# A change to a kernel

A Trainium2 kernel in raw Bass. Each change is traced through the code before it is run; then its result is given, and at the end why.

## The inputs

From the reference program:

~~~python
kernel_name = 'mk_adaln_d1_jaxref_r8_dc5eee'
_drawn_inputs = setup_inputs
def setup_inputs(seed: int=0):
    np.random.seed(seed)
    _w = jnp.asarray
    def _L0_attn_setup():
        import jax, jax.numpy as jnp
        import numpy as np
        B, S, H_DIM = (2, 256, 256)
        N_HEADS, D_HEAD = (16, 128)
        key = jax.random.key(seed)
        k1, k2, k3 = jax.random.split(key, 3)
        x = jax.random.normal(k1, (B, S, H_DIM), dtype=jnp.float32)
        w_qkv = jax.random.normal(k2, (H_DIM, 3 * N_HEADS * D_HEAD), dtype=jnp.float32) * 0.02
        w_o = jax.random.normal(k3, (N_HEADS * D_HEAD, H_DIM), dtype=jnp.float32) * 0.02
        return {'x': x, 'w_qkv': w_qkv, 'w_o': w_o}
    _L0_attn_in = _L0_attn_setup()
    def _L0_ffn_setup():
        import jax, jax.numpy as jnp
        import numpy as np
        B, L, D = (2, 128, 256)
        E, K = (8, 2)
        H, HS = (176, 352)
        key = jax.random.key(seed)
        ks = jax.random.split(key, 9)
        s = 0.02
        return {'x': jax.random.normal(ks[0], (B, L, D), dtype=jnp.float32), 'gate_w': jax.random.normal(ks[1], (E, D), dtype=jnp.float32) * s, 'w_gate': jax.random.normal(ks[2], (E, D, H), dtype=jnp.float32) * s, 'w_up': jax.random.normal(ks[3], (E, D, H), dtype=jnp.float32) * s, 'w_down': jax.random.normal(ks[4], (E, H, D), dtype=jnp.float32) * s, 'shgate_w': jax.random.normal(ks[5], (D,), dtype=jnp.float32) * s, 'shw_gate': jax.random.normal(ks[6], (D, HS), dtype=jnp.float32) * s, 'shw_up': jax.random.normal(ks[7], (D, HS), dtype=jnp.float32) * s, 'shw_down': jax.random.normal(ks[8], (HS, D), dtype=jnp.float32) * s}
    _L0_ffn_in = _L0_ffn_setup()
    _L0_c = _w((lambda *s: np.random.randn(*s).astype(np.float32) * 0.05)(8, 256))
    _L0_wmod = _w((lambda *s: np.random.randn(*s).astype(np.float32) * 0.05)(256, 6 * 256) * 256 ** (-0.5))
    _d = {'L0_attn_x': _L0_attn_in['x'], 'L0_attn_w_qkv': _L0_attn_in['w_qkv'], 'L0_attn_w_o': _L0_attn_in['w_o'], 'L0_ffn_gate_w': _L0_ffn_in['gate_w'], 'L0_ffn_w_gate': _L0_ffn_in['w_gate'], 'L0_ffn_w_up': _L0_ffn_in['w_up'], 'L0_ffn_w_down': _L0_ffn_in['w_down'], 'L0_ffn_shgate_w': _L0_ffn_in['shgate_w'], 'L0_ffn_shw_gate': _L0_ffn_in['shw_gate'], 'L0_ffn_shw_up': _L0_ffn_in['shw_up'], 'L0_ffn_shw_down': _L0_ffn_in['shw_down'], 'L0_c': _L0_c, 'L0_wmod': _L0_wmod}
    _x0 = _d['L0_attn_x']
    _d['L0_attn_x'] = jax.random.normal(jax.random.fold_in(jax.random.key(seed), 1), (8, 256, 256), dtype=_x0.dtype)
    del _x0
    return _d
def setup_inputs(seed=0):
    import zlib
    import numpy as np
    out = dict(_drawn_inputs(seed))
    spreads = {}
    factors = {'L0_ffn_gate_w': 8.0,
     'L0_ffn_w_gate': 8.0,
     'L0_ffn_w_up': 8.0,
     'L0_ffn_w_down': 8.0,
     'L0_ffn_shgate_w': 8.0,
     'L0_ffn_shw_gate': 8.0,
     'L0_ffn_shw_up': 8.0,
     'L0_ffn_shw_down': 8.0}
    for name, (base, spread) in spreads.items():
        noise = np.random.default_rng([zlib.crc32(name.encode()), seed]).standard_normal(out[name].shape)
        drawn = base * np.exp(spread * noise) if base else spread * noise
        out[name] = jnp.asarray(drawn.astype(out[name].dtype))
    for name, factor in factors.items():
        out[name] = (out[name] * factor).astype(out[name].dtype)
    return out
~~~

## The kernel

This version passes the check below. Parts that the changes do not touch are left out, as marked.

~~~python
from contextlib import ExitStack
import concourse.bass as bass
from concourse import mybir
P = 128
ALU = mybir.AluOpType
ACT = mybir.ActivationFunctionType
F32 = mybir.dt.float32
I32 = mybir.dt.int32
F32R = mybir.dt.float32r
AX_X = mybir.AxisListType.X
LN_EPS = 1e-5
NEWTON = 3
LN_LINKS = 5 + 3 * NEWTON
GATE_MIN = 0.25
SA, CA, GA, SB, CB, GB = range(6)
def adaln_block(nc, x, w_qkv, w_o, gate_w, w_gate, w_up, w_down, shgate_w, shw_gate, shw_up,
                shw_down, cond, wmod, ident_in, spread_in, order_in, out):
    B, S, D = x.shape
    HD = w_o.shape[0]
    DH = P
    NH = HD // DH
    DC = D // P
    TT = S // P
# ... lines 24 to 32 left out
    SCALE = float(DH) ** -0.5
    G = E + 1
    GP = G + G % 2
    UNITS = B * NH
# ... lines 37 to 40 left out
    with ctx:
# ... lines 42 to 47 left out
        mod = sb(keep, "mod", [P, 6, DC, B + 1])
        x1 = sb(keep, "x1", [P, B * TT, D])
        wraw = sb(keep, "wraw", [P, SLOTS, 4 * D])
        wq_hi = sb(early, "wq_hi", [P, NH, 3, DC, DH], F32R)
        wq_lo = sb(early, "wq_lo", [P, NH, 3, DC, DH], F32R)
        wo_hi = sb(early, "wo_hi", [P, NH, D], F32R)
        wo_lo = sb(early, "wo_lo", [P, NH, D], F32R)
        qk_hi = sb(early, "qk_hi", [P, 2, 2, S], F32R)
        qk_lo = sb(early, "qk_lo", [P, 2, 2, S], F32R)
        h_hi = sb(early, "h_hi", [P, DC, 2 * S], F32R)
        h_lo = sb(early, "h_lo", [P, DC, 2 * S], F32R)
        h_next = sb(early, "h_next", [P, DC, S])
        x_ln = sb(early, "x_ln", [P, TT, D])
        xn = sb(early, "xn", [P, TT, D])
        x_res = sb(early, "x_res", [P, TT, D])
        probs = sb(early, "probs", [P, 2, TT, S])
        psum_half = sb(early, "psum_half", [P, 2, S])
        psum = sb(early, "psum", [P, 2, S])
        psum_hi = sb(early, "psum_hi", [P, 2, S], F32R)
        psum_lo = sb(early, "psum_lo", [P, 2, S], F32R)
        ones = sb(early, "ones", [P, P], F32R)
        qsum = sb(early, "qsum", [P, 2, S])
        vals = sb(early, "vals", [P, 2, S])
        o_hi = sb(early, "o_hi", [P, 2, S], F32R)
        o_lo = sb(early, "o_lo", [P, 2, S], F32R)
        yT = sb(early, "yT", [P, DC, S])
        stats = sb(early, "stats", [P, TT, 6])
        mv = sb(early, "mv", [P, TT, 2])
        rstd = sb(early, "rstd", [P, TT])
        rtmp = sb(early, "rtmp", [P, TT])
        smax = sb(early, "smax", [P, 2, TT])
        nmax = sb(early, "nmax", [P, 2, TT])
        rsum = sb(early, "rsum", [P, 2, TT])
        rinv = sb(early, "rinv", [P, 2, TT])
        early.close()
        wmod_sb = x1[:].rearrange("p a b -> p (a b)")[:, 0:DC * 6 * D].rearrange("p (c n) -> p c n", c=DC)
        c_sb = wraw[0:B, SLOTS - 1, 0:D]
        cT = wraw[:, SLOTS - 1, D:D + DC * B].rearrange("p (c b) -> p c b", c=DC)
        cTs = wraw[:, SLOTS - 1, 2 * D:2 * D + DC * B].rearrange("p (c b) -> p c b", c=DC)
        mtmp = wraw[:, SLOTS - 1, 3 * D:3 * D + 2 * DC * B].rearrange("p (a c b) -> p a c b", a=2, c=DC)
# ... lines 88 to 97 left out
        h2_hi = sb(late, "h2_hi", [P, DC, B * S], F32R)
        h2_lo = sb(late, "h2_lo", [P, DC, B * S], F32R)
# ... lines 100 to 107 left out
        combT = sb(late, "combT", [2 * G, B * S], F32R)
# ... lines 109 to 139 left out
        bank = [ctx.enter_context(nc.psum_tensor(f"bank{i}", [P, 512], F32)) for i in range(8)]
        qk_ps = [bank[i][:].rearrange("p (a s) -> p a s", a=2) for i in (0, 1)]
        s_ps = [bank[i][:].rearrange("p (t s) -> p t s", t=TT) for i in (2, 3)]
        v_ps = [bank[i][:].rearrange("p (a s) -> p a s", a=2) for i in (4, 5)]
        acc = bank[6][:].rearrange("p (c s) -> p c s", c=DC)
        tr = bank[7][:].rearrange("p (c s) -> p c s", c=2)
# ... lines 146 to 152 left out
        mod_ready = sem("mod_ready")
        x_in = sem("x_in")
        xres_in = sem("xres_in")
        w_in = [sem(f"w_in{i}") for i in range(SLOTS)]
        w_hi_done = sem("w_hi_done")
        w_lo_done = sem("w_lo_done")
        ln_chain = sem("ln_chain")
        xn_done = sem("xn_done")
# ... lines 161 to 163 left out
        h_lo_done = sem("h_lo_done")
        qk_made = sem("qk_made")
        qk_hi_done = sem("qk_hi_done")
        qk_lo_done = sem("qk_lo_done")
        v_made = sem("v_made")
        s_made = sem("s_made")
        smax_done = sem("smax_done")
        nmax_done = sem("nmax_done")
        exp_done = sem("exp_done")
        rinv_done = sem("rinv_done")
        half_done = sem("half_done")
        psum_done = sem("psum_done")
        psum_hi_done = sem("psum_hi_done")
        psum_lo_done = sem("psum_lo_done")
        ones_done = sem("ones_done")
        qsum_done = sem("qsum_done")
        vals_done = sem("vals_done")
        o_hi_done = sem("o_hi_done")
        o_lo_done = sem("o_lo_done")
        wo_done = sem("wo_done")
        y_done = sem("y_done")
        y_tr = sem("y_tr")
        x1_done = sem("x1_done")
# ... lines 187 to 215 left out
        fu_done = sem("fu_done")
        fc_done = sem("fc_done")
        f_hi_done = sem("f_hi_done")
        f_lo_done = sem("f_lo_done")
        d_made = sem("d_made")
        y2_done = sem("y2_done")
        y2_tr = sem("y2_tr")
        x2_done = sem("x2_done")
        out_done = sem("out_done")
        def f32(ap):
            return ap.bitcast(F32)
        x_v = x.rearrange("b (t p) d -> b p t d", p=P)
        out_v = out.rearrange("b (t p) d -> p (b t) d", p=P)
# ... lines 229 to 235 stand in the diff
            sp.dma_start(ident[:], ident_in).then_inc(cst_in, 16)
            sp.dma_start(c_sb, cond).then_inc(cst_in, 16)
            wmod_v = wmod.rearrange("(c p) n -> p c n", p=P)
            sp.dma_start(wmod_sb[:, :, 0:2 * D], wmod_v[:, :, 0:2 * D]).then_inc(wmod_in[0], 16)
            sp.dma_start(x_ln[:], x_v[0]).then_inc(x_in, 16)
            def head_weights(h):
                if h >= SLOTS:
                    sp.wait_ge(w_lo_done, h - SLOTS + 1)
                if h == SLOTS - 1:
                    sp.wait_ge(mod_ready, 1)
                slot = wraw[:, h % SLOTS, :]
                dst = slot[:, 0:3 * D].rearrange("p (a c d) -> p a c d", a=3, c=DC)
                for a in range(3):
                    sp.dma_start(dst[:, a], wqkv_v[h][:, a]).then_inc(w_in[h % SLOTS], 16)
                sp.dma_start(slot[:, 3 * D:4 * D], wo_v[h]).then_inc(w_in[h % SLOTS], 16)
            head_weights(0)
            head_weights(1)
            sp.dma_start(wmod_sb[:, :, 2 * D:6 * D], wmod_v[:, :, 2 * D:6 * D]).then_inc(wmod_in[1], 16)
            sp.dma_start(x_res[:], x_v[0]).then_inc(xres_in, 16)
            for h in range(2, NH):
                head_weights(h)
                if h == SLOTS:
                    sp.wait_ge(xn_done, 1)
                    sp.dma_start(x_ln[:], x_v[1]).then_inc(x_in, 16)
            sp.wait_ge(w_lo_done, NH)
            sp.dma_start(draw[:, 0:FE, :], w_down.rearrange("e h d -> (e h) d").rearrange(
                "(j p) d -> p j d", p=P)).then_inc(dw_in, 16)
            full = HS // P
            sp.dma_start(draw[:, FE:FE + full, :], shw_down[0:full * P, :].rearrange(
# ... lines 265 to 278 stand in the diff
                for c in range(DC):
                    sp.dma_start(raw[:, c, 0:E * H].rearrange("p (e h) -> p e h", e=E),
                                 w[:, c * P:(c + 1) * P, :].rearrange("e p h -> p e h")).then_inc(fw_in, 16)
                sp.dma_start(raw[:, :, E * H:NF], shw.rearrange("(c p) h -> p c h", p=P)).then_inc(fw_in, 16)
            sp.wait_ge(x1_done, B)
            sp.dma_start(gw_sb[0:E, :], gate_w).then_inc(small_in, 16)
            sp.dma_start(gw_sb[E:G, :], shgate_w.rearrange("(a d) -> a d", a=1)).then_inc(small_in, 16)
            sp.dma_start(order, order_in.rearrange("p (t e) -> p t e", t=TPT)).then_inc(rank_in, 16)
            for q in range(0, FT * P, NT):
                n = min(NT, FT * P - q)
                if q:
                    sp.wait_ge(spread_done, q // NT)
                sp.dma_start(spread_raw[:, 0:n], spread_in[:, q:q + n]).then_inc(piece_in, 16)
            with sp.Fori(0, TILES) as t:
                sp.wait_ge(x2_done, t + 1)
                sp.dma_start(out_v[:, bass.ds(t * TPT, TPT), :], x2[:]).then_inc(out_done, 16)
            sp.wait_ge(out_done, 16 * TILES)
        @block.tensor
        def _(pe):
            def three(dst, lhs, rhs, start, stop, skip=False):
                n = len(lhs)
                for k in range(n):
                    for m, (i, j) in enumerate(((0, 0), (1, 0), (0, 1))):
                        mm = nc.tensor.matmul(dst, lhs[k][i], rhs[k][j], start=start and k == 0 and m == 0,
                                              stop=stop and k == n - 1 and m == 2, skip_group_check=skip)
                return mm
            pe.wait_ge(cst_in, 32)
            for c in range(DC):
                mm = nc.tensor.transpose(bank[0][:, c * B:(c + 1) * B], c_sb[:, c * P:(c + 1) * P], ident[0:B, 0:B])
            mm.then_inc(c_tr, 1)
            pe.wait_ge(c_silu, 1)
            mps = bank[1][:, 0:MODS * B].rearrange("p (m b) -> p m b", m=MODS)
            for part, (a, z) in enumerate(((0, 2 * DC), (2 * DC, MODS))):
                pe.wait_ge(wmod_in[part], 16)
                for m in range(a, z):
                    for c in range(DC):
                        mm = nc.tensor.matmul(mps[:, m, :] if part == 0 else bank[5][:, m * B:(m + 1) * B],
                                              wmod_sb[:, c, m * P:(m + 1) * P], cTs[:, c, :],
                                              start=c == 0, stop=c == DC - 1)
                mm.then_inc(mod_made, 1)
            def x_transposes(b):
                pe.wait_ge(xn_done, b + 1)
                if not isinstance(b, int) or b >= 2:
                    pe.wait_ge(x1_done, b - 1)
                for c in range(DC):
                    for t in range(TT):
                        mm = nc.tensor.transpose(tr[:, c, t * P:(t + 1) * P], xn[:, t, c * P:(c + 1) * P], ident[:])
                mm.then_inc(xn_tr, 1)
            def y_transposes(b):
                pe.wait_ge(y_done, b + 1)
                pe.wait_ge(hn_done, min(b + 2, B) if isinstance(b, int) else b + 2)
                for t in range(TT):
# ... lines 331 to 395 stand in the diff
                step(0, h)
            with pe.Fori(1, B) as b:
                for h in range(NH):
                    step(b, h)
            for h in range(STEP_YT + 1):
                step(B, h)
            tra, trb = (bank[i][:].rearrange("p (c s) -> p c s", c=2) for i in (5, 6))
            acc2 = [bank[3], bank[4]]
            pe.wait_ge(small_in, 32)
            pe.wait_ge(x1_done, B)
            for c in range(DC):
                mm = nc.tensor.transpose(bank[7][:, c * GP:c * GP + G], gw_sb[:, c * P:(c + 1) * P], ident[0:G, 0:G])
            mm.then_inc(gw_tr, 1)
            def rows_transposes(g):
# ... lines 410 to 412 left out
                for c in range(DC):
                    for t in range(TPT):
                        mm = nc.tensor.transpose((bank[5], bank[6])[c][:, t * P:(t + 1) * P],
                                                 xn2[:, t, c * P:(c + 1) * P], ident[:])
                mm.then_inc(xn2_tr, 1)
            def logits(g):
# ... lines 419 to 423 left out
                for t in range(TPT):
                    q = slice((g * TPT + t) * P, (g * TPT + t + 1) * P)
                    mm = three(bank[7][:, t * GP:(t + 1) * GP],
                               [(h2_hi[:, c, q], h2_lo[:, c, q]) for c in range(DC)],
                               [(gw_hi[:, c, :], gw_lo[:, c, :]) for c in range(DC)], True, True)
                mm.then_inc(lg_made, 1)
            def comb_transposes(g):
                pe.wait_ge(comb_done, g + 1)
                for t in range(TPT):
                    mm = nc.tensor.transpose(bank[7][0:2 * G, t * P:(t + 1) * P], comb2[:, t, :], ident[:])
                mm.then_inc(comb_tr, 1)
            def features(t, j, first):
                i = t * FT + j
                n = rows_of[j]
                f = slice(j * P, j * P + n)
                rhs = [(h2_hi[:, c, bass.ds(t * NT, NT)], h2_lo[:, c, bass.ds(t * NT, NT)]) for c in range(DC)]
# ... lines 440 to 445 left out
                three(bank[0][0:n, :], [(g_hi[:, c, f], g_lo[:, c, f]) for c in range(DC)], rhs,
# ... lines 447 to 453 left out
                three(bank[1][0:n, :], [(u_hi[:, c, f], u_lo[:, c, f]) for c in range(DC)], rhs,
                      True, True).then_inc(u_made, 1)
                nc.tensor.matmul(bank[2][0:n, :], spread[:, f], combT[:, bass.ds(t * NT, NT)],
                                 start=True, stop=True).then_inc(c_made, 1)
            def down(t, j, first, i):
# ... lines 459 to 462 left out
                if j == 0 and not (isinstance(t, int) and t == 0):
                    pe.wait_ge(y2_done, t)
                for c in range(DC):
                    q = slice(c * P, (c + 1) * P)
                    mm = three(acc2[c][:], [(d_hi[0:n, j, q], d_lo[0:n, j, q])],
                               [(f_hi[0:n, j % 2, :], f_lo[0:n, j % 2, :])], j == 0, j == FT - 1, skip=True)
                mm.then_inc(d_made, 1)
            def out_transposes(t):
                pe.wait_ge(y2_done, t + 1)
                if not (isinstance(t, int) and t == 0):
                    pe.wait_ge(x2_done, t)
                for k in range(TPT):
                    for c in range(DC):
                        mm = nc.tensor.transpose((tra, trb)[k // 2][:, k % 2, c * P:(c + 1) * P],
                                                 y2T[:, c, k * P:(k + 1) * P], ident[:])
                mm.then_inc(y2_tr, 1)
# ... lines 479 to 499 left out
                        down(t, j - 1, False, t * FT + j - 1)
                    if j == 2:
                        out_transposes(t - 1)
            down(TILES - 1, FT - 1, False, TILES * FT - 1)
            out_transposes(TILES - 1)
        @block.scalar
        def _(act):
            act.wait_ge(c_tr, 1)
            nc.scalar.activation(cTs, bank[0][:, 0:DC * B].rearrange("p (c b) -> p c b", c=DC),
                                 ACT.Silu).then_inc(c_silu, 1)
            def copy(dst, src):
                return nc.scalar.activation(dst, src, ACT.Copy)
            def split_head(h):
                act.wait_ge(w_in[h % SLOTS], 64 * (h // SLOTS + 1))
# ... lines 514 to 558 stand in the diff
            for h in range(NH):
                step(0, h)
# ... lines 561 to 567 stand in the diff
                if j == 0:
                    act.wait_ge(dw_in, 48)
                copy(d_hi[0:n, j, :], draw[0:n, j, :]).then_inc(d_hi_done, 1)
            def split_features(j):
                f = slice(j * P, j * P + rows_of[j])
                if j == 0:
                    act.wait_ge(fw_in, 96)
                copy(g_hi[:, :, f], graw[:, :, f])
                copy(u_hi[:, :, f], uraw[:, :, f]).then_inc(gu_hi_done, 1)
            def rows2_hi(g):
                act.wait_ge(h2_done, g + 1)
                copy(h2_hi[:, :, g * NT:(g + 1) * NT], h2[:]).then_inc(h2_hi_done, 1)
            def gates_exp(g):
                act.wait_ge(gate_sub, g + 1)
                nc.scalar.activation(pe_[:, :, 0:G], pe_[:, :, 0:G], ACT.Exp).then_inc(gate_exp, 1)
            def comb_out(g):
                act.wait_ge(comb_tr, g + 1)
                copy(combT[:, g * NT:(g + 1) * NT], bank[7][0:2 * G, 0:NT]).then_inc(combT_done, 1)
            def product_hi(i, j, first):
# ... lines 587 to 591 left out
                copy(f_hi[0:n, j % 2, :], fu[0:n, r, :]).then_inc(f_hi_done, 1)
# ... lines 593 to 598 left out
            act.wait_ge(x1_done, B)
            pieces = -(-FT * P // NT)
            for k in range(pieces):
                act.wait_ge(piece_in, 16 * (k + 1))
                q, n = k * NT, min(NT, FT * P - k * NT)
                copy(spread[:, q:q + n], spread_raw[:, 0:n]).then_inc(spread_done, 1)
# ... lines 605 to 633 left out
        def _(dve):
            def lo(dst, src, hi):
                return nc.vector.tensor_tensor(dst, src, f32(hi), ALU.subtract)
# ... lines 637 to 648 left out
            def deviation(link, v, y, t):
                ts, stt = nc.vector.tensor_scalar, nc.vector.scalar_tensor_tensor
                link(ts(v, v, LN_EPS, None, ALU.add))
                link(ts(t.bitcast(I32), v.bitcast(I32), 1, None, ALU.arith_shift_right))
                link(ts(y.bitcast(I32), t.bitcast(I32), -1.0, float(0x5F3759DF), ALU.mult, ALU.add))
                for _ in range(NEWTON):
                    link(stt(t, y, -0.5, y, ALU.mult, ALU.mult))
                    link(nc.vector.tensor_tensor(t, t, v, ALU.mult))
                    link(stt(y, t, 1.5, y, ALU.add, ALU.mult))
            link(mod_chain, nc.vector.memset(mod[:], 0.0))
            def gate(k, src):
                sgn, mag = mtmp[:, 0], mtmp[:, 1]
                link(mod_chain, nc.vector.tensor_scalar(sgn, src, 0.0, 2.0, ALU.is_ge, ALU.mult))
                link(mod_chain, nc.vector.tensor_scalar(sgn, sgn, -1.0, None, ALU.add))
                link(mod_chain, nc.vector.tensor_tensor(mag, sgn, src, ALU.mult))
                link(mod_chain, nc.vector.tensor_scalar(mag, mag, GATE_MIN, None, ALU.max))
                link(mod_chain, nc.vector.tensor_tensor(mod[:, k, :, 0:B], sgn, mag, ALU.mult))
            dve.wait_ge(c_tr, 1)
            def normalise(b):
                link = counted(ln_chain, LN_LINKS * b)
                dve.wait_ge(x_in, 16 * (b + 1))
                for t in range(TT):
                    st = nc.vector.bn_stats(stats[:, t, :], x_ln[:, t, :])
                link(st)
                nc.vector.memset(rtmp[:], 0.0)
                for t in range(TT):
# ... lines 675 to 677 left out
                if not isinstance(b, int) or b:
                    dve.wait_ge(xn_tr, b)
                for t in range(TT):
                    st = nc.vector.tensor_scalar(xn[:, t, :], x_ln[:, t, :], mv[:, t, 0:1], rstd[:, t:t + 1],
                                                 ALU.subtract, ALU.mult)
                st.then_inc(xn_done, 1)
            def modulate(b):
                dve.wait_ge(xn_tr, b + 1)
                q = bass.ds((b % 2) * S, S)
                for c in range(DC):
                    args = (tr[:, c, :], mod[:, CA, c, bass.ds(b, 1)], mod[:, SA, c, bass.ds(b, 1)])
                    nc.vector.tensor_scalar(h_next[:, c, :], *args, ALU.mult, ALU.add)
                    if c == 0 and (not isinstance(b, int) or b >= 2):
                        dve.wait_ge(v_made, (b - 1) * NH)
                    m = nc.vector.tensor_scalar(h_hi[:, c, q], *args, ALU.mult, ALU.add)
                m.then_inc(hn_done, 1)
                dve.wait_ge(hn_done, b + 1)
                lo(h_lo[:, :, q], h_next[:], h_hi[:, :, q]).then_inc(h_lo_done, 1)
            normalise(0)
            dve.wait_ge(mod_made, 1)
            mps = bank[1][:, 0:MODS * B].rearrange("p (k c b) -> p k c b", k=6, c=DC)
            link(mod_chain, nc.vector.tensor_copy(mod[:, SA, :, 0:B], mps[:, SA]))
            link(mod_chain, nc.vector.tensor_scalar(mod[:, CA, :, 0:B], mps[:, CA], 1.0, None, ALU.add))
            modulate(0)
            nc.vector.tensor_scalar(ones[:], ident[:], 0.0, 1.0, ALU.mult, ALU.add).then_inc(ones_done, 1)
            dve.wait_ge(mod_made, 2)
            mps2 = bank[5][:, 0:MODS * B].rearrange("p (k c b) -> p k c b", k=6, c=DC)
            link(mod_chain, nc.vector.tensor_copy(mod[:, SB, :, 0:B], mps2[:, SB]))
            link(mod_chain, nc.vector.tensor_scalar(mod[:, CB, :, 0:B], mps2[:, CB], 1.0, None, ALU.add))
# ... lines 707 to 766 stand in the diff
                for h in range(NH):
                    step(b, h)
            for h in range(STEP_X1 + 1):
                step(B, h)
            def normalise2(g):
                rows = x1[:, g * TPT:(g + 1) * TPT, :]
                for t in range(TPT):
                    st = nc.vector.bn_stats(stats2[:, t, :], rows[:, t, :])
                link(ln2_chain, st)
                for t in range(TPT):
                    st = nc.vector.bn_aggr(mv2[:, t, :], stats2[:, t, :])
                link(ln2_chain, st)
                deviation(lambda ins: link(ln2_chain, ins), mv2[:, :, 1], rstd2, rtmp2)
                if g:
                    dve.wait_ge(xn2_tr, g)
                for t in range(TPT):
                    st = nc.vector.tensor_scalar(xn2[:, t, :], rows[:, t, :], mv2[:, t, 0:1],
                                                 rstd2[:, t:t + 1], ALU.subtract, ALU.mult)
                st.then_inc(xn2_done, 1)
            def modulate2(g):
# ... lines 787 to 789 left out
                for c in range(DC):
                    for k in range(BPT):
                        b, q = g * BPT + k, slice(k * S, (k + 1) * S)
                        m = nc.vector.tensor_scalar(h2[:, c, q], bank[5 + c][:, q], mod[:, CB, c, b:b + 1],
                                                    mod[:, SB, c, b:b + 1], ALU.mult, ALU.add)
                m.then_inc(h2_done, 1)
                dve.wait_ge(h2_hi_done, g + 1)
                q = slice(g * NT, (g + 1) * NT)
                lo(h2_lo[:, :, q], h2[:], h2_hi[:, :, q]).then_inc(h2_lo_done, 1)
            def wide(ap, n=E):
                return ap.unsqueeze(2).to_broadcast([P, TPT, n])
            def expert_weights(g):
# ... lines 802 to 804 left out
                link(gate_chain, red(m1, logit[:, :, 0:E], AX_X, ALU.max))
                link(gate_chain, tt(pe_[:, :, 0:E], logit[:, :, 0:E], wide(m1), ALU.subtract))
                ts(pe_[:, :, E:G], logit[:, :, E:G], -1.0, None, ALU.mult).then_inc(gate_sub, 1)
                dve.wait_ge(gate_exp, g + 1)
                link(gate_chain, red(rr, pe_[:, :, 0:E], AX_X, ALU.add))
                link(gate_chain, nc.vector.reciprocal(rr, rr))
                link(gate_chain, tt(pr, pe_[:, :, 0:E], wide(rr), ALU.mult))
                def largest(src, m, sel):
                    link(gate_chain, red(m, src, AX_X, ALU.max))
                    link(gate_chain, tt(sel, src, wide(m), ALU.is_equal))
                    link(gate_chain, tt(sel, sel, order, ALU.mult))
                    link(gate_chain, red(kk, sel, AX_X, ALU.max))
# ... lines 817 to 820 left out
                link(gate_chain, nc.vector.scalar_tensor_tensor(tmp8, sel1, -2.0, pr, ALU.mult, ALU.add))
                largest(tmp8, m2, sel2)
                link(gate_chain, tt(rr, m1, m2, ALU.add))
                link(gate_chain, nc.vector.reciprocal(rr, rr))
                link(gate_chain, tt(sel1, sel1, sel2, ALU.add))
                link(gate_chain, tt(sel1, sel1, pr, ALU.mult))
                link(gate_chain, tt(comb[:, :, 0:E], sel1, wide(rr), ALU.mult))
                link(gate_chain, ts(m1, pe_[:, :, E], 1.0, None, ALU.add))
                link(gate_chain, nc.vector.reciprocal(comb[:, :, E], m1))
# ... lines 830 to 835 left out
            def product_lo(i, j):
# ... lines 837 to 839 left out
                lo(f_lo[0:n, j % 2, :], fu[0:n, r, :], f_hi[0:n, j % 2, :]).then_inc(f_lo_done, 1)
            def product(i, j, first):
# ... lines 842 to 847 left out
                nc.vector.tensor_tensor(fu[0:n, r, :], fs[0:n, :], bank[1][0:n, :], ALU.mult).then_inc(fu_done, 1)
                dve.wait_ge(fu_done, i + 1)
                dve.wait_ge(c_made, i + 1)
                nc.vector.tensor_tensor(fu[0:n, r, :], fu[0:n, r, :], bank[2][0:n, :], ALU.mult).then_inc(fc_done, 1)
            def scaled_output(t):
                dve.wait_ge(d_made, (t + 1) * FT)
                if not (isinstance(t, int) and t == 0):
                    dve.wait_ge(y2_tr, t)
                for c in range(DC):
                    for k in range(BPT):
                        q = slice(k * S, (k + 1) * S)
                        m = nc.vector.tensor_scalar(y2T[:, c, q], bank[3 + c][:, q],
                                                    mod[:, GB, c, bass.ds(BPT * t + k, 1)], None, ALU.mult)
                m.then_inc(y2_done, 1)
            def residual(t):
                dve.wait_ge(y2_tr, t + 1)
                if not (isinstance(t, int) and t == 0):
                    dve.wait_ge(out_done, 16 * t)
                for k in range(2):
                    src = bank[5 + k][:].rearrange("p (c s) -> p c s", c=2)
                    m = nc.vector.tensor_tensor(x2[:, 2 * k:2 * k + 2, :], x1[:, bass.ds(t * TPT + 2 * k, 2), :],
                                                src, ALU.add)
                m.then_inc(x2_done, 1)
            dve.wait_ge(x1_done, B)
# ... lines 872 to 877 left out
            lo(gw_lo[:], gwT, gw_hi[:]).then_inc(gw_done, 1)
# ... lines 879 to 907 left out
        def _(pool):
            def split_head(h):
                pool.wait_ge(w_hi_done, h + 1)
                raw = wraw[:, h % SLOTS, :]
                nc.gpsimd.tensor_tensor(wq_lo[:, h].rearrange("p a c d -> p (a c d)"), raw[:, 0:3 * D],
                                        f32(wq_hi[:, h].rearrange("p a c d -> p (a c d)")), ALU.subtract)
                nc.gpsimd.tensor_tensor(wo_lo[:, h, :], raw[:, 3 * D:4 * D], f32(wo_hi[:, h, :]),
                                        ALU.subtract).then_inc(w_lo_done, 1)
            def psum_lo_part(i, r):
                pool.wait_ge(psum_hi_done, i + 1)
                nc.gpsimd.tensor_tensor(psum_lo[:, r, :], psum[:, r, :], f32(psum_hi[:, r, :]),
                                        ALU.subtract).then_inc(psum_lo_done, 1)
            for h in range(3):
                split_head(h)
            for h in range(NH):
                if h + 3 < NH:
                    split_head(h + 3)
                psum_lo_part(h, h % 2)
            with pool.Fori(1, B) as b:
                for h in range(NH):
                    psum_lo_part(b * NH + h, h % 2)
            for j in range(FT):
                n = rows_of[j]
                f = slice(j * P, j * P + n)
# ... lines 932 to 963 left out
~~~

## The check

Each version is built for the chip and then run in the instruction-level simulator with its race detector on. The run must end, and the outputs must be finite and agree with the reference within bounds. A version can fail by a data race, a semaphore race, a deadlock, NaN or inf, wrong values, a read of memory that it has not written, or a refusal by the build. The simulator fills memory that was never written with NaN and refuses most reads of bytes that still belong to an earlier tile. The race detector takes semaphore waits and drains, with what follows from them, as order. Queue order serves between TensorE's matmuls and transposes, except in the row-tile case below; on another engine it does not order a compute instruction's write after an earlier compute instruction's read, whatever the distance. It also counts as data races, when nothing orders them, two engines on one PSUM bank and 32-partition quadrant, reads included; two matmuls from different row tiles of one tiling mode into one bank and quadrant; and two Pool instructions in which different Q7 cores both read or both write the same 16 partitions, the cores being counted from each operand's start partition. A wait on an engine's compute instruction covers its earlier compute instructions. Most reads of SBUF or PSUM bytes last written under another tensor's name are refused, padding included.

## Change 1, to the kernel above

~~~diff
--- before.py
+++ after.py
@@ -229,7 +229,16 @@
         wqkv_v = w_qkv.rearrange("(c p) (a h d) -> h p a c d", p=P, a=3, h=NH)
         wo_v = w_o.rearrange("(h p) n -> h p n", p=P)
         MODS = 6 * DC
-        STEP_Y, STEP_YT, STEP_X1, STEP_LN, STEP_XT, STEP_HN = 3, 5, 6, 7, 10, 11
+        LAG = dict(scores=1, smax=1, exp=2, qsum_p=3, v=4, qsum=5, vals=5, split=6, wo=7)
+        STEP_Y = LAG["wo"]
+        STEP_LN, STEP_YT, STEP_X1, STEP_XT, STEP_HN = STEP_Y + 1, STEP_Y + 2, STEP_Y + 3, STEP_Y + 4, STEP_Y + 5
+        def turn(b, h, lag, stage):
+            bb, g = (b, h - lag) if h >= lag else (b - 1, h - lag + NH)
+            if not isinstance(b, int) or (0 <= bb < B):
+                stage(bb, g, bb * NH + g)
+        def wait(eng, s, value):
+            if not isinstance(value, int) or value > 0:
+                eng.wait_ge(s, value)
         block = ctx.enter_context(nc.Block())
         @block.sync
         def _(sp):
@@ -265,14 +274,14 @@
                 "(j p) d -> p j d", p=P)).then_inc(dw_in, 16)
             sp.dma_start(draw[0:HS - full * P, FE + full, :], shw_down[full * P:HS, :]).then_inc(dw_in, 16)
             with sp.Fori(1, B - 1) as b:
+                sp.wait_ge(xn_done, b + 1)
+                sp.dma_start(x_ln[:], x_v[b + 1]).then_inc(x_in, 16)
                 sp.wait_ge(x1_done, b)
                 sp.dma_start(x_res[:], x_v[b]).then_inc(xres_in, 16)
-                sp.wait_ge(xn_done, b + 1)
-                sp.dma_start(x_ln[:], x_v[b + 1]).then_inc(x_in, 16)
+            sp.wait_ge(xn_done, B)
+            sp.dma_start(x_ln[:], x_v[B - 1]).then_inc(x_in, 16)
             sp.wait_ge(x1_done, B - 1)
             sp.dma_start(x_res[:], x_v[B - 1]).then_inc(xres_in, 16)
-            sp.wait_ge(xn_done, B)
-            sp.dma_start(x_ln[:], x_v[B - 1]).then_inc(x_in, 16)
             sp.wait_ge(qk_made, UNITS)
             sp.wait_ge(v_made, UNITS)
             for raw, w, shw in ((graw, w_gate, shw_gate), (uraw, w_up, shw_up)):
@@ -331,65 +340,59 @@
                     for c in range(DC):
                         mm = nc.tensor.transpose(tr[:, t, c * P:(c + 1) * P], yT[:, c, t * P:(t + 1) * P], ident[:])
                 mm.then_inc(y_tr, 1)
+            def queries_keys(b, g, u):
+                if isinstance(b, int) and b == 0:
+                    pe.wait_ge(w_lo_done, g + 1)
+                if g == 0:
+                    pe.wait_ge(h_lo_done, b + 1)
+                wait(pe, qk_lo_done, u - 1)
+                for a in range(2):
+                    mm = three(qk_ps[g % 2][:, a, :],
+                               [(wq_hi[:, g, a, c, :], wq_lo[:, g, a, c, :]) for c in range(DC)],
+                               act_rows(b), True, True)
+                mm.then_inc(qk_made, 1)
+            def act_rows(b):
+                q = bass.ds((b % 2) * S, S)
+                return [(h_hi[:, c, q], h_lo[:, c, q]) for c in range(DC)]
+            def scores(b, g, u):
+                r = g % 2
+                pe.wait_ge(qk_lo_done, u + 1)
+                wait(pe, exp_done, u - 1)
+                for t in range(TT):
+                    q = slice(t * P, (t + 1) * P)
+                    mm = three(s_ps[r][:, t, :], [(qk_hi[:, r, 0, q], qk_lo[:, r, 0, q])],
+                               [(qk_hi[:, r, 1, :], qk_lo[:, r, 1, :])], True, True)
+                mm.then_inc(s_made, 1)
+            def values(b, g, u):
+                r = g % 2
+                if isinstance(b, int) and u == 0:
+                    pe.wait_ge(mod_ready, 1)
+                    pe.wait_ge(ones_done, 1)
+                wait(pe, vals_done, u - 1)
+                three(v_ps[r][:, 0, :], [(wq_hi[:, g, 2, c, :], wq_lo[:, g, 2, c, :]) for c in range(DC)],
+                      act_rows(b), True, True)
+                pe.wait_ge(psum_lo_done, u + 1)
+                nc.tensor.matmul(v_ps[r][:, 1, :], ones[:], psum_hi[:, r, :], start=True, stop=False)
+                nc.tensor.matmul(v_ps[r][:, 1, :], ones[:], psum_lo[:, r, :], start=False,
+                                 stop=True).then_inc(v_made, 1)
+            def project(b, g, u):
+                if g == 0:
+                    wait(pe, y_done, b)
+                pe.wait_ge(o_lo_done, u + 1)
+                for c in range(DC):
+                    f = slice(c * P, (c + 1) * P)
+                    mm = three(acc[:, c, :], [(wo_hi[:, g, f], wo_lo[:, g, f])],
+                               [(o_hi[:, g % 2, :], o_lo[:, g % 2, :])], g == 0 and c == 0,
+                               g == NH - 1 and c == DC - 1, skip=True)
+                mm.then_inc(wo_done, 1)
             def step(b, h):
-                i = b * NH + h
-                first = isinstance(b, int)
-                new = not first or i < UNITS
-                def has(lag):
-                    return not first or 0 <= i - lag < UNITS
-                def act_rows(lag):
-                    bb = b if h >= lag else b - 1
-                    q = bass.ds((bb % 2) * S, S)
-                    return [(h_hi[:, c, q], h_lo[:, c, q]) for c in range(DC)]
-                if new:
-                    if first:
-                        pe.wait_ge(w_lo_done, h + 1)
-                    if h == 0:
-                        pe.wait_ge(h_lo_done, b + 1)
-                    if not first or i >= 2:
-                        pe.wait_ge(qk_lo_done, i - 1)
-                    for a in range(2):
-                        mm = three(qk_ps[h % 2][:, a, :],
-                                   [(wq_hi[:, h, a, c, :], wq_lo[:, h, a, c, :]) for c in range(DC)],
-                                   act_rows(0), True, True)
-                    mm.then_inc(qk_made, 1)
-                if has(1):
-                    r = (h - 1) % 2
-                    pe.wait_ge(qk_lo_done, i)
-                    if not first or i >= 3:
-                        pe.wait_ge(exp_done, i - 2)
-                    for t in range(TT):
-                        q = slice(t * P, (t + 1) * P)
-                        mm = three(s_ps[r][:, t, :], [(qk_hi[:, r, 0, q], qk_lo[:, r, 0, q])],
-                                   [(qk_hi[:, r, 1, :], qk_lo[:, r, 1, :])], True, True)
-                    mm.then_inc(s_made, 1)
-                if has(3):
-                    g = (h - 3) % NH
-                    if g == 0 and (not first or b >= 1):
-                        pe.wait_ge(y_done, b)
-                    pe.wait_ge(o_lo_done, i - 2)
-                    for c in range(DC):
-                        f = slice(c * P, (c + 1) * P)
-                        mm = three(acc[:, c, :], [(wo_hi[:, g, f], wo_lo[:, g, f])],
-                                   [(o_hi[:, g % 2, :], o_lo[:, g % 2, :])], g == 0 and c == 0,
-                                   g == NH - 1 and c == DC - 1, skip=True)
-                    mm.then_inc(wo_done, 1)
-                if has(2):
-                    g, r = (h - 2) % NH, h % 2
-                    if not first or i >= 4:
-                        pe.wait_ge(vals_done, i - 3)
-                    if first and i == 2:
-                        pe.wait_ge(mod_ready, 1)
-                        pe.wait_ge(ones_done, 1)
-                    three(v_ps[r][:, 0, :], [(wq_hi[:, g, 2, c, :], wq_lo[:, g, 2, c, :]) for c in range(DC)],
-                          act_rows(2), True, True)
-                    pe.wait_ge(psum_lo_done, i - 1)
-                    nc.tensor.matmul(v_ps[r][:, 1, :], ones[:], psum_hi[:, r, :], start=True, stop=False)
-                    nc.tensor.matmul(v_ps[r][:, 1, :], ones[:], psum_lo[:, r, :], start=False,
-                                     stop=True).then_inc(v_made, 1)
-                if new and h == STEP_XT:
+                turn(b, h, 0, queries_keys)
+                turn(b, h, LAG["scores"], scores)
+                turn(b, h, LAG["wo"], project)
+                turn(b, h, LAG["v"], values)
+                if h == STEP_XT and not (isinstance(b, int) and b == B):
                     x_transposes(b + 1)
-                if (not first or b >= 1) and h == STEP_YT:
+                if h == STEP_YT and not (isinstance(b, int) and b == 0):
                     y_transposes(b - 1)
             x_transposes(0)
             for h in range(NH):
@@ -514,45 +517,39 @@
                 raw = wraw[:, h % SLOTS, :]
                 copy(wq_hi[:, h].rearrange("p a c d -> p (a c d)"), raw[:, 0:3 * D])
                 copy(wo_hi[:, h, :], raw[:, 3 * D:4 * D]).then_inc(w_hi_done, 1)
+            def split_qk(b, g, u):
+                act.wait_ge(qk_made, u + 1)
+                wait(act, s_made, u - 1)
+                copy(qk_hi[:, g % 2], qk_ps[g % 2]).then_inc(qk_hi_done, 1)
+            def exponentials(b, g, u):
+                r = g % 2
+                wait(act, psum_done, u - 1)
+                act.wait_ge(nmax_done, u + 1)
+                for t in range(TT):
+                    e = nc.scalar.activation(probs[:, r, t, :], s_ps[r][:, t, :], ACT.Exp,
+                                             bias=nmax[:, r, t:t + 1], scale=SCALE,
+                                             accum_out=rsum[:, r, t:t + 1])
+                e.then_inc(exp_done, 1)
+            def split_psum(b, g, u):
+                wait(act, v_made, u - 1)
+                act.wait_ge(psum_done, u + 1)
+                copy(psum_hi[:, g % 2, :], psum[:, g % 2, :]).then_inc(psum_hi_done, 1)
+            def query_sums(b, g, u):
+                wait(act, vals_done, u - 1)
+                act.wait_ge(v_made, u + 1)
+                copy(qsum[:, g % 2, :], v_ps[g % 2][:, 1, :]).then_inc(qsum_done, 1)
+            def split_values(b, g, u):
+                wait(act, wo_done, u - 1)
+                act.wait_ge(vals_done, u + 1)
+                copy(o_hi[:, g % 2, :], vals[:, g % 2, :]).then_inc(o_hi_done, 1)
             def step(b, h):
-                i = b * NH + h
-                first = isinstance(b, int)
-                new = not first or i < UNITS
-                r3 = (h - 3) % 2
-                def has(lag):
-                    return not first or 0 <= i - lag < UNITS
-                if first and b == 0 and h + 3 < NH:
+                if isinstance(b, int) and b == 0 and h + 3 < NH:
                     split_head(h + 3)
-                if has(3):
-                    if not first or i >= 5:
-                        act.wait_ge(vals_done, i - 4)
-                    act.wait_ge(v_made, i - 2)
-                    copy(qsum[:, r3, :], v_ps[r3][:, 1, :]).then_inc(qsum_done, 1)
-                if new:
-                    act.wait_ge(qk_made, i + 1)
-                    if not first or i >= 2:
-                        act.wait_ge(s_made, i - 1)
-                    copy(qk_hi[:, h % 2], qk_ps[h % 2]).then_inc(qk_hi_done, 1)
-                if has(1):
-                    r = (h - 1) % 2
-                    if not first or i >= 3:
-                        act.wait_ge(psum_done, i - 2)
-                    act.wait_ge(nmax_done, i)
-                    for t in range(TT):
-                        e = nc.scalar.activation(probs[:, r, t, :], s_ps[r][:, t, :], ACT.Exp,
-                                                 bias=nmax[:, r, t:t + 1], scale=SCALE,
-                                                 accum_out=rsum[:, r, t:t + 1])
-                    e.then_inc(exp_done, 1)
-                if has(3):
-                    act.wait_ge(vals_done, i - 2)
-                    if not first or i >= 5:
-                        act.wait_ge(wo_done, i - 4)
-                    copy(o_hi[:, r3 % 2, :], vals[:, r3 % 2, :]).then_inc(o_hi_done, 1)
-                if has(1):
-                    act.wait_ge(psum_done, i)
-                    if not first or i >= 3:
-                        act.wait_ge(v_made, i - 2)
-                    copy(psum_hi[:, r, :], psum[:, r, :]).then_inc(psum_hi_done, 1)
+                turn(b, h, LAG["qsum"], query_sums)
+                turn(b, h, LAG["split"], split_values)
+                turn(b, h, LAG["exp"], exponentials)
+                turn(b, h, 0, split_qk)
+                turn(b, h, LAG["qsum_p"], split_psum)
             split_head(0)
             split_head(1)
             split_head(2)
@@ -561,7 +558,7 @@
             with act.Fori(1, B) as b:
                 for h in range(NH):
                     step(b, h)
-            for h in range(3):
+            for h in range(LAG["wo"]):
                 step(B, h)
             def split_down(j):
                 n = rows_of[j]
@@ -707,60 +704,68 @@
             gate(GA, mps2[:, GA])
             gate(GB, mps2[:, GB])
             nc.vector.memset(mtmp[:, 0, 0, 0:1], 0.0).then_inc(mod_ready, 1)
+            def split_qk(b, g, u):
+                dve.wait_ge(qk_hi_done, u + 1)
+                lo(qk_lo[:, g % 2], qk_ps[g % 2], qk_hi[:, g % 2]).then_inc(qk_lo_done, 1)
+            def row_max(b, g, u):
+                r = g % 2
+                dve.wait_ge(s_made, u + 1)
+                nc.vector.tensor_reduce(smax[:, r, :], s_ps[r], AX_X, ALU.max).then_inc(smax_done, 1)
+                dve.wait_ge(smax_done, u + 1)
+                nc.vector.tensor_scalar(nmax[:, r, :], smax[:, r, :], -SCALE, None, ALU.mult).then_inc(nmax_done, 1)
+            def row_inverse(b, g, u):
+                dve.wait_ge(exp_done, u + 1)
+                nc.vector.reciprocal(rinv[:, g % 2, :], rsum[:, g % 2, :]).then_inc(rinv_done, 1)
+            def half_sum(b, g, u):
+                r = g % 2
+                dve.wait_ge(rinv_done, u + 1)
+                nc.vector.tensor_scalar(psum_half[:, r, :], probs[:, r, 0, :], rinv[:, r, 0:1], None,
+                                        ALU.mult).then_inc(half_done, 1)
+            def full_sum(b, g, u):
+                r = g % 2
+                wait(dve, psum_lo_done, u - 1)
+                dve.wait_ge(half_done, u + 1)
+                nc.vector.scalar_tensor_tensor(psum[:, r, :], probs[:, r, 1, :], rinv[:, r, 1:2],
+                                               psum_half[:, r, :], ALU.mult, ALU.add).then_inc(psum_done, 1)
+            def times_v(b, g, u):
+                r = g % 2
+                wait(dve, o_lo_done, u - 1)
+                dve.wait_ge(qsum_done, u + 1)
+                nc.vector.tensor_tensor(vals[:, r, :], v_ps[r][:, 0, :], qsum[:, r, :],
+                                        ALU.mult).then_inc(vals_done, 1)
+            def split_values(b, g, u):
+                r = g % 2
+                dve.wait_ge(o_hi_done, u + 1)
+                lo(o_lo[:, r, :], vals[:, r, :], o_hi[:, r, :]).then_inc(o_lo_done, 1)
+            def gated_output(b):
+                dve.wait_ge(wo_done, (b + 1) * NH)
+                wait(dve, y_tr, b)
+                for c in range(DC):
+                    m = nc.vector.tensor_scalar(yT[:, c, :], acc[:, c, :], mod[:, GA, c, bass.ds(b, 1)],
+                                                None, ALU.mult)
+                m.then_inc(y_done, 1)
+            def residual1(b):
+                dve.wait_ge(y_tr, b + 1)
+                dve.wait_ge(xres_in, 16 * (b + 1))
+                nc.vector.tensor_tensor(x1[:, bass.ds(TT * b, TT), :], x_res[:], tr, ALU.add).then_inc(x1_done, 1)
             def step(b, h):
-                i = b * NH + h
-                first = isinstance(b, int)
-                new = not first or i < UNITS
-                def has(lag):
-                    return not first or 0 <= i - lag < UNITS
-                if new:
-                    dve.wait_ge(qk_hi_done, i + 1)
-                    lo(qk_lo[:, h % 2], qk_ps[h % 2], qk_hi[:, h % 2]).then_inc(qk_lo_done, 1)
-                r = (h - 1) % 2
-                if has(1):
-                    dve.wait_ge(s_made, i)
-                    nc.vector.tensor_reduce(smax[:, r, :], s_ps[r], AX_X, ALU.max).then_inc(smax_done, 1)
-                    dve.wait_ge(smax_done, i)
-                    nc.vector.tensor_scalar(nmax[:, r, :], smax[:, r, :], -SCALE, None,
-                                            ALU.mult).then_inc(nmax_done, 1)
-                if has(3):
-                    r3 = (h - 3) % 2
-                    if not first or i >= 5:
-                        dve.wait_ge(o_lo_done, i - 4)
-                    dve.wait_ge(qsum_done, i - 2)
-                    nc.vector.tensor_tensor(vals[:, r3, :], v_ps[r3][:, 0, :], qsum[:, r3, :],
-                                            ALU.mult).then_inc(vals_done, 1)
-                if (not first or b >= 1) and h == STEP_Y:
-                    dve.wait_ge(wo_done, b * NH)
-                    if not first or b >= 2:
-                        dve.wait_ge(y_tr, b - 1)
-                    for c in range(DC):
-                        m = nc.vector.tensor_scalar(yT[:, c, :], acc[:, c, :], mod[:, GA, c, bass.ds(b - 1, 1)],
-                                                    None, ALU.mult)
-                    m.then_inc(y_done, 1)
-                if (not first or b >= 1) and h == STEP_X1:
-                    dve.wait_ge(y_tr, b)
-                    dve.wait_ge(xres_in, 16 * b)
-                    nc.vector.tensor_tensor(x1[:, bass.ds(TT * (b - 1), TT), :], x_res[:], tr,
-                                            ALU.add).then_inc(x1_done, 1)
-                if new and h == STEP_LN:
+                last = isinstance(b, int) and b == B
+                some = not (isinstance(b, int) and b == 0)
+                if some and h == STEP_Y:
+                    gated_output(b - 1)
+                turn(b, h, LAG["qsum_p"], row_inverse)
+                turn(b, h, LAG["vals"], times_v)
+                turn(b, h, LAG["qsum_p"], half_sum)
+                turn(b, h, LAG["split"], split_values)
+                turn(b, h, LAG["qsum_p"], full_sum)
+                turn(b, h, LAG["smax"], row_max)
+                turn(b, h, 0, split_qk)
+                if some and h == STEP_X1:
+                    residual1(b - 1)
+                if not last and h == STEP_LN:
                     normalise(b + 1)
-                if new and h == STEP_HN:
+                if not last and h == STEP_HN:
                     modulate(b + 1)
-                if has(1):
-                    dve.wait_ge(exp_done, i)
-                    nc.vector.reciprocal(rinv[:, r, :], rsum[:, r, :]).then_inc(rinv_done, 1)
-                    dve.wait_ge(rinv_done, i)
-                    nc.vector.tensor_scalar(psum_half[:, r, :], probs[:, r, 0, :], rinv[:, r, 0:1], None,
-                                            ALU.mult).then_inc(half_done, 1)
-                    if not first or i >= 3:
-                        dve.wait_ge(psum_lo_done, i - 2)
-                    dve.wait_ge(half_done, i)
-                    nc.vector.scalar_tensor_tensor(psum[:, r, :], probs[:, r, 1, :], rinv[:, r, 1:2],
-                                                   psum_half[:, r, :], ALU.mult, ALU.add).then_inc(psum_done, 1)
-                if has(3):
-                    dve.wait_ge(o_hi_done, i - 2)
-                    lo(o_lo[:, r3, :], vals[:, r3, :], o_hi[:, r3, :]).then_inc(o_lo_done, 1)
             for h in range(NH):
                 step(0, h)
             with dve.Fori(1, B) as b:
~~~

### Trace

1. The hunks, in order (NH=16, B=8, UNITS=128).
 - Setup: a `LAG` table. STEP_Y=7, STEP_LN=8, STEP_YT=9, STEP_X1=10, STEP_XT=11, STEP_HN=12. Helpers `turn` and `wait`.
 - SP: `x_ln` (after `xn_done`) now loads before `x_res` (after `x1_done`), in the loop and in the tail.
 - PE: stages at lags 0 (queries_keys), 1 (scores), 7 (project), 4 (values). Banks 0-6.
 - ACT: lags 5 (qsum), 6 (o_hi), 2 (exp), 0 (qk_hi), 3 (psum_hi). The tail becomes 7 steps.
 - DVE: gated_output, then lags 3, 5, 3, 6, 3, 1, 0, then residual1, normalise, modulate.
 - Pool is unchanged. No shape or allocation changes.

2. `turn` on its edges. Static b=0, h=2, lag 4 gives bb=-1, skipped. Loop b=1, h=2, lag 4 gives bb=0, g=14, u=14. Static b=8, h=6, lag 7 gives bb=7, g=15, u=127; h=7 gives bb=8, skipped. The last units fall at tail steps 3 (values), 4 (qsum, vals), 5 (split) and 6 (project). ACT runs h=0..6, PE h=0..9 and DVE h=0..10, so every unit runs once on each engine. `wait` drops only static values of 0 or less. The one symbolic value that can be zero is `y_tr` at b=1, a wait already met.

3. Can the new order cycle? With s as the global step, PE step s waits for `qk_lo` of s-2 and s-1, `exp` of s-3 (ACT step s-1), `o_lo` of s-7 (DVE s-1), `vals` of s-6 (DVE s-1), and `psum_lo` of s-4 (Pool, after ACT s-1). PE step s therefore needs only ACT and DVE steps up to s-1.
 ACT step s needs, in order: `v_made` of s-5 (PE s-1); `vals` of s-6 (DVE s-1) and `wo_done` of s-8 (PE s-1); `nmax` of s-2 and `psum_done` of s-4 (DVE s-1); `qk_made` of s (PE s); then `psum_done` of s-3 from DVE step s.
 DVE step s reaches full_sum after `exp` of s-3 (ACT s-1), `qsum` of s-5 and `o_hi` of s-6. The last two are the first two stages of ACT step s. Its row_max and split_qk come later and need PE s and ACT's qk copy, which precedes ACT's psum copy. No cycle.

4. Does Pool's fixed program stall the weights? It runs `split_head(h+3)` and then `psum_lo_part(h)`. Head k comes after part k-4, whose psum_hi is at ACT step k-1. PE first needs head k at step k, so that holds.
 ACT step s begins with `split_head(s+3)`. That needs SP's reload of the slot, `w_lo_done` for head s+3-SLOTS, hence Pool part s-1-SLOTS, hence ACT step s+2-SLOTS. This has to be at most s-1, so SLOTS must be at least 3. The value is not printed.
 With SLOTS=2, though, `head_weights(1)` would wait for `mod_ready` before the second `wmod` DMA is issued. `mod_ready` needs `mod_made` 2, which needs that DMA, so the passing kernel would hang. SLOTS=1 would hang the same way at head 0. SLOTS is at least 3 and the chain holds.

5. SP against the new LN position. DVE's normalise(2) is at (1,8) and waits `x_in` 48; residual1(0) is at (1,10). SP at b=1 waits `xn_done` 2 (normalise(1), at (0,8)), loads x_v[2], then waits `x1_done` 1. The load precedes the blocking wait; the old order would have stalled here, the new one does not. Middle, b=4: `xn_done` 5 from (3,8), then `x1_done` 4 from (4,10). Last: `xn_done` 8 from (6,8) and the dummy load, which brings `x_in` to 144 for normalise(8) at (7,8). Then `x1_done` 7 from (7,10) and x_res[7], `xres_in` 128, for residual1(7) at (8,10). Each load on a semaphore is issued only after a consumer has waited for the previous one, so counts from two flights cannot mix.

6. Bank 7 (`tr`). In batch b the sequence is y_transposes(b-1) at PE 9, residual1 at DVE 10, x_transposes(b+1) at PE 11 after `x1_done` b, and modulate(b+1) at DVE 12 after `xn_tr` b+2. The next y_transposes waits `hn_done` b+2. For the final y_transposes(7), min() asks `hn_done` for only 8 while modulate(8) also reads `tr`. Is that read ordered? It also waits `y_done` 8, issued at DVE (8,7), after DVE's own `dve.wait_ge(hn_done, b + 1)` with b=8. Ordered. For static b=0, x_transposes(1) follows PE's `h_lo_done` 1 wait, after modulate(0).

7. Bank 6. gated_output(b-1) at (b,7) waits `wo_done` 16b; its last project is at PE (b,6). `project` with g==0 at (b,7) waits `y_done` b before its start matmul writes the bank. That output heads DVE step (b,7) and needs nothing later from PE. `yT` reuse waits `y_tr` b-1. Closed.

8. h slots. modulate(b+1) at (b,12) overwrites the half used by batch b-1 after `v_made` 16b. The last such values is at PE (b,3), and the earlier queries_keys precede it in PE order. values takes its half from bb, so (b,0..3) reads (b-1)%2, still intact. The new half is first read at (b+1,0) behind `h_lo_done` b+2.

9. Two-deep buffers, unit u against u-2, where DVE and ACT queue order gives no write-after-read.
 - `qk_ps`: PE waits `qk_lo_done` u-1. `qk_hi`: ACT waits `s_made` u-1; `qk_lo` inherits it through `qk_hi_done`.
 - `s_ps`: `exp_done` u-1 covers ACT, and through `nmax_done` DVE's reduce. `smax` and `nmax` are reached through `s_made` and the same chain.
 - `probs`, `rsum`: ACT waits `psum_done` u-1. `rinv` and `psum_half` are written behind `exp_done` u+1, which carries that wait.
 - `psum`: `psum_lo_done` u-1 covers Pool and, through `psum_hi_done`, ACT. `psum_hi`: `v_made` u-1, which includes PE's wait on `psum_lo_done`. Pool inherits it for `psum_lo`.
 - `v_ps`: `vals_done` u-1, after the qsum copy. `qsum`: `vals_done` u-1. `vals`: `o_lo_done` u-1. `o_hi`: `wo_done` u-1, and `o_lo` through `o_hi_done`.
 Each lag pair stays inside two slots because each writer waits. PSUM readers of one bank run in series: ACT then DVE on qk_ps and v_ps, DVE then ACT on s_ps. No pair shares a bank and quadrant unordered.

10. Read-after-write inside DVE. half_sum waits `rinv_done`, full_sum `half_done`, nmax `smax_done`; the vals subtract waits `o_hi_done`, which follows `vals_done`. The times_v placed between row_inverse and half_sum touches neither `rinv` nor `psum_half`.

11. Start-up banks. Bank 1 held modulation results, read by DVE before modulate(0), and PE waits `h_lo_done` 1. Bank 5 is first overwritten by values u=1, after u=0 waited `mod_ready` and `ones_done`.

12. Late memory over early. SP's graw/uraw loads follow `v_made` 128. At that point project is done only to unit 124, where the old order guaranteed 126; unit 127 was outstanding in both, so `wo_hi`/`wo_lo` head 15 and one `o` slot were already live. The placements are left out. ACT's late work starts after o_hi of unit 127 and behind `act.wait_ge(x1_done, B)`, the same guarantees as before.

13. Weighing. No fault appears in the printed lines. The riskiest new access is normalise(b+1), now ahead of residual1, closed by SP's moved `sp.wait_ge(xn_done, b + 1)` load. Next is Pool's lagging psum part, closed by SLOTS being at least 3. The residue is the unseen overlay in step 12. The forecast is a pass.

Verdict before the run: it passes the check (chance of passing: 88 in 100).

### Result

The version passed the check.

## Why change 1 passed

A near version deadlocked:

~~~text
DeadlockException: Deadlock detected!
simulate(): machine quiescent with 9 timeline(s) still parked — deadlock:
  Core 0: DVE waits for SP, SP waits for DVE.
  The program has branches, so an instruction said to be still to come may never run.
  Core 0: DVE is stuck at I-3989 (BNStats, kernel.py:668): x_in (Sem109) is 32 and must be >= 48. SP I-159 (DMACopy, kernel.py:280) would add 16, but comes 4 instructions after I-5328, where SP is stuck; 1 more instruction would add to it.
[cut]
~~~

From that version to this one:

~~~diff
--- before.py
+++ after.py
@@ -275,12 +275,12 @@
             sp.dma_start(draw[0:HS - full * P, FE + full, :], shw_down[full * P:HS, :]).then_inc(dw_in, 16)
             with sp.Fori(1, B - 1) as b:
+                sp.wait_ge(xn_done, b + 1)
+                sp.dma_start(x_ln[:], x_v[b + 1]).then_inc(x_in, 16)
                 sp.wait_ge(x1_done, b)
                 sp.dma_start(x_res[:], x_v[b]).then_inc(xres_in, 16)
-                sp.wait_ge(xn_done, b + 1)
-                sp.dma_start(x_ln[:], x_v[b + 1]).then_inc(x_in, 16)
+            sp.wait_ge(xn_done, B)
+            sp.dma_start(x_ln[:], x_v[B - 1]).then_inc(x_in, 16)
             sp.wait_ge(x1_done, B - 1)
             sp.dma_start(x_res[:], x_v[B - 1]).then_inc(xres_in, 16)
-            sp.wait_ge(xn_done, B)
-            sp.dma_start(x_ln[:], x_v[B - 1]).then_inc(x_in, 16)
             sp.wait_ge(qk_made, UNITS)
             sp.wait_ge(v_made, UNITS)
~~~

The order can most easily break between SP's two loads. The change moves `normalise(b + 1)` to `STEP_LN`, 8, ahead of `residual1(b - 1)` at `STEP_X1`, 10. In loop pass b=1, DVE waits `x_in` 48 for normalise(2) before it can raise `x1_done` to 1. SP waits `xn_done` 2, already raised by normalise(1) at step (0,8), loads `x_v[2]`, and only then meets `sp.wait_ge(x1_done, b)`. The load that DVE needs is therefore never behind the wait that DVE must satisfy.

The near version kept the old SP order. Its message shows DVE at BNStats with `x_in` 32, needing 48, and the DMACopy that would add 16 (I-159) behind SP's stuck I-5328. The stuck wait is likely `sp.wait_ge(x1_done, b)` at b=1, since the message does not name its semaphore.

In the kernel before the change that order was safe, because `STEP_X1` was 6 and `STEP_LN` 7: `x1_done` rose before DVE asked for the next `x_ln`.

The deciding rule comes from the code: each engine's program meets its waits in the order written, so a load placed after an unmet wait is not issued. The message confirms it. The tail carries the same swap; a stall there is not run.

On a chip. No chip run of this version is shown, and a pass in the simulator leaves that open.

The trace in hindsight. The forecast was right. Step 5 decided it: it put normalise(2) at (1,8), residual1(0) at (1,10), and said the old SP order "would have stalled here", which the near run shows with `x_in` 32 against 48. Recounted, nine `x_ln` loads give 144 and eight `x_res` loads give 128.

One sentence of step 3 is too broad: PE step s does not need only ACT and DVE steps up to s-1, because `project` with g==0 at (b,7) waits `y_done` b, which DVE raises in step (b,7) itself. Step 7 covers that case, since `gated_output(b - 1)` heads the DVE step and needs only PE (b,6), so the finding of no cycle stands. 

Step 4 rests on an unprinted SLOTS, bounded at 3 or more by a sound argument. Step 12 rests on left-out placements and stays incomplete: after `v_made` 128, project is certain only through unit 124, so the operands of units 125 and 126 are newly outstanding as well. The pass settles that overlay doubt for the simulator only.

To carry over. When a change moves one consumer stage ahead of another on an engine, compare the new order with the order in which the loading queue waits and issues their loads; a load must not sit behind a wait that only a later stage of that consumer can satisfy.
